# A change to a kernel

A Trainium2 kernel in raw Bass. Each change is traced through the code before it is run; then its result is given, and at the end why.

## The inputs

The reference program's inputs, by name, type and shape:

~~~text
x: float32 [32, 112, 256]
ctx_1024: float32 [32, 375, 256]
L0_attn_norm_w: float32 [256]
L0_attn_norm_b: float32 [256]
L0_attn_qkv_w: float32 [768, 256]
L0_attn_qkv_b: float32 [768]
L0_attn_proj_w: float32 [256, 256]
L0_attn_proj_b: float32 [256]
L0_xattn_w_cq: float32 [256]
L0_xattn_b_cq: float32 []
L0_xattn_w_c: float32 [256]
L0_xattn_b_c: float32 []
L0_xattn_w_q: float32 [256]
L0_xattn_b_q: float32 []
L0_xattn_W_l: float32 [256, 1024]
L0_xattn_b_l: float32 [256]
L0_ffn_gate_w: float32 [8, 256]
L0_ffn_correction_bias: float32 [8]
L0_ffn_Wg: float32 [8, 256, 128]
L0_ffn_Wu: float32 [8, 256, 128]
L0_ffn_Wd: float32 [8, 128, 256]
L0_ffn_Wg_s: float32 [256, 128]
L0_ffn_Wu_s: float32 [256, 128]
L0_ffn_Wd_s: float32 [128, 256]
~~~

## The kernel

This version passes the check below. Parts that the changes do not touch are left out, as marked.

~~~python
from contextlib import ExitStack
import numpy as np
import concourse.bass as bass
from concourse import mybir
F32 = mybir.dt.float32
F32R = mybir.dt.float32r
ALU = mybir.AluOpType
ACT = mybir.ActivationFunctionType
AX = mybir.AxisListType.X
P = 128
STREAMS = 4
LN_EPS = 1e-5
NEXP = 8
# ... lines 14 to 17 left out
def is_first(g):
    return isinstance(g, int) and g == 0
def f32(ap):
    return ap.bitcast(F32)
def decoder_layer(nc, x, ctx, ctx_t, norm_w, norm_b, qkv_wt, qk_b, v_b, proj_wt, proj_b, w_cq, b_cq, w_c, b_c,
                  w_q, b_q, wl_t, b_l, gate_t, corr, wg, wu, wd, wg_s, wu_s, wd_s, ident_in, tri8_in,
                  tri4_in, diag_in, out):
    B, L, D = x.shape
    S = ctx.shape[1]
    KB = D // P
    I = wg.shape[2]
# ... lines 29 to 32 left out
    TOK = G * L
# ... lines 34 to 37 left out
    NE = NEXP + 1
    assert D == 256 and I == P and NSB * SB == S and NG2 * FFN_TOKENS == NT and NG2 % 2 == 1
    x2_dram = nc.dram_tensor("x2_scratch", (NT, D), F32, kind="Internal").ap()
    cw_dram = nc.dram_tensor("cw_scratch", (2, NEXP, FFN_TOKENS), F32, kind="Internal").ap()
# ... lines 42 to 46 left out
    with outer:
        bank = [outer.enter_context(nc.psum_tensor(f"bank{n}", [P, 512], F32)) for n in range(8)]
# ... lines 49 to 51 left out
        def osb(name, shape, dt=F32):
            return outer.enter_context(nc.sbuf_tensor(name, shape, dt))
        def osem(name):
            return outer.enter_context(nc.semaphore(name))
        T = FFN_TILES
        assert T == G and FFN_TOKENS >= TOK and KB * TOK >= 2 * KB * I + D
        h_bank = bank[6:8]
        x2b = osb("x2b", [L, G, D])
        h3 = osb("h3", [P, T, D])
        x2n = osb("x2n", [P, T, D])
        h3_hi0, h3_lo0 = osb("h3_hi0", [P, KB, FFN_TOKENS], F32R), osb("h3_lo0", [P, KB, FFN_TOKENS], F32R)
        shared_hi, shared_lo = osb("shared_hi", [P, KB * TOK], F32R), osb("shared_lo", [P, KB * TOK], F32R)
        mhalf2, eps2 = osb("mhalf2", [P, T]), osb("eps2", [P, T])
        gate_f = osb("gate_f", [P, KB, NEXP])
        gate = osb("gate", [P, KB, 2 * NEXP], F32R)
        corr_w = osb("corr_w", [P, NEXP])
        tri8, tri4 = osb("tri8", [P, 8, 8]), osb("tri4", [P, 4, 4])
        lgt = osb("lgt", [2 * NEXP, FFN_TOKENS])
        st3, mv3, r3a, r3 = osb("st3", [P, T, 6]), osb("mv3", [P, T, 2]), osb("r3a", [P, T]), osb("r3", [P, T])
        x2n_in, half_ok = osem("norm_x2_in"), osem("mhalf_set")
        st3_ok, mv3_ok, r3a_ok, r3_ok, h3_ok = osem("ln3_stats"), osem("ln3_moments"), osem("ln3_var_eps"), osem("ln3_rstd"), osem("h3_ready")
        t_h3, h3_hi_ok, h3_lo_ok = osem("h3_transposed"), osem("h3_hi_ready"), osem("h3_lo_ready")
        shared_in, shared_hi_ok, shared_lo_ok = osem("shared_expert_in"), osem("shared_expert_hi"), osem("shared_expert_lo")
        gate_in, gate_hi_ok, gate_ok = osem("gate_in"), osem("gate_hi"), osem("gate_ready")
        wk_in = osem("routing_constants_in")
        lg_mm, lgt_ok = osem("logits_product"), osem("logits_copied")
        t_lg, lg2_ok, lg_ok, eneg_ok = osem("logits_transposed"), osem("logits_halves"), osem("logits_ready"), osem("logits_exp")
        route = osem("routing_step")
        t_cw, cwt_ok, cw_st = osem("cw_transposed"), osem("cw_copied"), osem("cw_stored")
        gu_mm = osem("gate_up_product")
        w01_in, w01_hi_ok, w01_lo_ok = osem("experts01_in"), osem("experts01_hi"), osem("experts01_lo")
        wqkv_hi, wqkv_lo = osb("wqkv_hi", [P, KB, 3 * D], F32R), osb("wqkv_lo", [P, KB, 3 * D], F32R)
        w_f01 = osb("w_f01", [P, 2, 2 * KB * I + D])
        assert 2 * KB * I + D == 3 * D and KB == 2
        lg2 = osb("lg2", [P, T, 2 * NEXP])
        lg, den, score, scorec, choice, wsel, cw = (osb(n, [P, T, NEXP]) for n in ("lg", "den", "score", "scorec", "choice", "wsel", "cw"))
        gsum, grank, gmask = (osb(n, [P, T, 4]) for n in ("gsum", "grank", "gmask"))
        g_gt, g_eq = osb("g_gt", [P, T, 4, 4]), osb("g_eq", [P, T, 4, 4])
        e_gt, e_eq = osb("e_gt", [P, T, 8, 8]), osb("e_eq", [P, T, 8, 8])
        erank, wsum, winv = osb("erank", [P, T, NEXP]), osb("wsum", [P, T]), osb("winv", [P, T])
        cwt = osb("cwt", [NEXP, FFN_TOKENS])
        ctxf = osb("ctxf", [P, G, NSB, D])
        xt_all, res_all = osb("xt", [P, G, D]), osb("res", [P, G, D])
# ... lines 95 to 100 stand in the diff
        sg = [xt_all[:, 2 * b:2 * b + 2, :].rearrange("p g d -> p (g d)") for b in range(2)]
        af = [res_all[:, 2 * b:2 * b + 2, :].rearrange("p g d -> p (g d)") for b in range(2)]
        wx_in = [osem(f"expert{e}_in") for e in range(NEXP)]
        cw_in, cw_rest_in = osem("cw_early_in"), osem("cw_rest_in")
        sg_ok, sgw_ok, af_ok, a_hi_ok, a_lo_ok = osem("silu_ready"), osem("silu_weighted"), osem("act_ready"), osem("act_hi"), osem("act_lo")
        ROUTE_STEPS = 23
        ORDER = [NEXP] + list(range(NEXP))
        x2_g = x2_dram.rearrange("(t p) d -> p t d", p=P)
        GU = 2 * KB * I
        def gate_up_weights(w):
            return w[:, 0:GU].rearrange("p (h k n) -> p h k n", h=2, k=KB)
# ... lines 112 to 119 left out
        def h3_high(act, g, h3_hi):
            for k in range(KB):
                act.wait_ge(t_h3, KB * g + k + 1)
                act.activation(h3_hi[:, k, :], h_bank[k][:, :], ACT.Copy).then_inc(h3_hi_ok, 1)
# ... lines 124 to 140 left out
        def normalise3(dve, g):
# ... lines 142 to 145 left out
            for t in range(T):
                dve.tensor_scalar(h3[:, t, :], x2n[:, t, :], mv3[:, t, 0:1], r3[:, t:t + 1], ALU.subtract,
                                  ALU.mult).then_inc(h3_ok, 1)
        def h3_low(dve, g, h3_hi, h3_lo):
            for k in range(KB):
                dve.wait_ge(h3_hi_ok, KB * g + k + 1)
                dve.tensor_tensor(h3_lo[:, k, :], h_bank[k][:, :], f32(h3_hi[:, k, :]), ALU.subtract).then_inc(h3_lo_ok, 1)
        def logits(pe, g, h3_hi, h3_lo, b):
            pe.wait_ge(h3_lo_ok, KB * (g + 1))
            for k in range(KB):
                pe.matmul(b[0:2 * NEXP, :], gate[:, k, :], h3_lo[:, k, :], start=(k == 0), stop=False)
                last = pe.matmul(b[0:2 * NEXP, :], gate[:, k, :], h3_hi[:, k, :], start=False, stop=(k == KB - 1))
            last.then_inc(lg_mm, 1)
        def copy_logits(act, g, b):
            act.wait_ge(lg_mm, g + 1)
            act.activation(lgt[:, :], b[0:2 * NEXP, :], ACT.Copy).then_inc(lgt_ok, 1)
        def turn_logits(pe, g):
            for t in range(T):
                last = pe.transpose(h_bank[1][:, t * 2 * NEXP:(t + 1) * 2 * NEXP], lgt[:, t * P:(t + 1) * P],
                                    ident[0:2 * NEXP, 0:2 * NEXP])
            last.then_inc(t_lg, 1)
        def turn_cw(pe, g, b):
            pe.wait_ge(route, ROUTE_STEPS * (g + 1))
            for t in range(T):
                last = pe.transpose(b[0:NEXP, t * P:(t + 1) * P], cw[:, t, :], ident[:, :])
# ... lines 171 to 174 left out
        def copy_cw(act, g, b):
# ... lines 176 to 178 left out
            act.activation(cwt[:, :], b[0:NEXP, :], ACT.Copy).then_inc(cwt_ok, 1)
        def sum_logits(dve, g):
            dve.wait_ge(t_lg, g + 1)
            dve.tensor_copy(lg2[:, :, :], h_bank[1][:, 0:T * 2 * NEXP].rearrange("p (t n) -> p t n", t=T)).then_inc(lg2_ok, 1)
            dve.wait_ge(lg2_ok, g + 1)
            dve.tensor_tensor(lg[:, :, :], lg2[:, :, 0:NEXP], lg2[:, :, NEXP:2 * NEXP], ALU.add).then_inc(lg_ok, 1)
# ... lines 185 to 194 left out
        def route_groups(dve, g):
# ... lines 196 to 201 left out
            step(dve.tensor_tensor(scorec[:, :, :], score[:, :, :], corr_w[:, :].unsqueeze(1).to_broadcast([P, T, NEXP]), ALU.add))
# ... lines 203 to 206 left out
            step(dve.tensor_tensor(g_eq[:, :, :, :], g_eq[:, :, :, :], tri4[:, :, :].unsqueeze(1).to_broadcast([P, T, 4, 4]), ALU.mult))
# ... lines 208 to 210 left out
            step(dve.tensor_tensor(choice[:, :, :].rearrange("p t (a b) -> p t a b", b=2), halves,
                                   gmask[:, :, :].unsqueeze(3).to_broadcast([P, T, 4, 2]), ALU.mult))
        def route_experts(dve, g):
# ... lines 214 to 217 left out
            step(dve.tensor_tensor(e_eq[:, :, :, :], e_eq[:, :, :, :], tri8[:, :, :].unsqueeze(1).to_broadcast([P, T, 8, 8]), ALU.mult))
# ... lines 219 to 221 left out
            step(dve.tensor_tensor(wsel[:, :, :], score[:, :, :], erank[:, :, :], ALU.mult))
# ... lines 223 to 225 left out
            step(dve.tensor_tensor(wsel[:, :, :], wsel[:, :, :], winv[:, :].unsqueeze(2).to_broadcast([P, T, NEXP]), ALU.mult))
            step(dve.tensor_scalar(cw[:, :, :], wsel[:, :, :], EXPERT_SCALE, None, ALU.mult))
        with ExitStack() as c1:
            def sb(name, shape, dt=F32):
                return c1.enter_context(nc.sbuf_tensor(name, shape, dt))
            def sem(name):
                return c1.enter_context(nc.semaphore(name))
            v_bank = bank[6:8]
            z_bank = bank[4:6]
            m_bank = bank[6]
            t_bank = bank[7]
            tmp_all = sb("tmp", [P, G, 512])
# ... lines 238 to 244 stand in the diff
            nw, nb, nwq = sb("nw", [P, KB]), sb("nb", [P, KB]), sb("nwq", [P, KB])
            qk_rows = sb("qk_rows", [P, 2 * D], F32R)
            two_ones = sb("two_ones", [P, L], F32R)
            v_bias, v_bias0 = sb("v_bias", [P, KB]), sb("v_bias0", [P, KB])
# ... lines 249 to 273 left out
            cw_flat = cw_wide0[:, :, :].rearrange("p e t -> p (e t)")
# ... lines 275 to 283 left out
            assert GU + D == (KB + 1) * D
            q2c = sb("q2c", [P, G, KB])
            cb = ctw
            w_in, wp_in, wl_in, x_in = sem("qkv_weights_in"), sem("proj_weights_in"), sem("l_weights_in"), sem("x_in")
            early_in, late_in = sem("early_constants_in"), sem("late_constants_in")
            cx_in = [sem(f"context{j}_in") for j in range(G)]
            wide = sem("nb_widened")
            nwq_ok, qk_bias_ok = sem("q_norm_scale"), sem("qk_bias_sum")
            w_split, wp_hi_ok, wp_lo_ok = sem("qkv_weights_split"), sem("proj_weights_hi"), sem("proj_weights_lo")
            wl_hi_ok, wl_lo_ok = sem("l_weights_hi"), sem("l_weights_lo")
            bias_mm, vbias_mm, bias_ok = sem("bias_product"), sem("v_bias_product"), sem("bias_ready")
            consts = sem("constants_set")
            st1_ok, mv1_ok, ln1_step = sem("ln1_stats"), sem("ln1_moments"), sem("ln1_scalars")
            hh_ok, res0_ok, res_ok = sem("hh_ready"), sem("residual_scaled"), sem("residual_ready")
            t_h, h_hi_ok, h_lo_ok = sem("h_transposed"), sem("h_hi_ready"), sem("h_lo_ready")
            rows_set, rows_ok = sem("bias_rows_set"), sem("bias_rows_ready")
            qk_mm, qk_ok = sem("qk_product"), sem("qk_copied")
            v_mm, v_ok = sem("v_product"), sem("v_ready")
            sc_mm, smx_ok, exp_ok, sinv_ok = sem("scores_product"), sem("scores_max"), sem("scores_exp"), sem("scores_inv_sum")
            w_hi_ok, w_lo_ok = sem("probs_hi_ready"), sem("probs_lo_ready")
            g_mm, g_ok = sem("probs_proj_product"), sem("probs_proj_copied")
            ao_mm, x1_ok, st2_ok, mv2_ok = sem("attention_out"), sem("x1_ready"), sem("ln2_stats"), sem("ln2_moments")
            r2a_ok, r2_ok, c_ok, x1b_ok = sem("ln2_var_eps"), sem("ln2_rstd"), sem("c_ready"), sem("x1_biased")
            rdot_ok = sem("row_term_ready")
            t_c, ct_ok, c_hi_ok, c_lo_ok = sem("c_transposed"), sem("ct_ready"), sem("c_hi_ready"), sem("c_lo_ready")
            ctw01_ok, ctw23_ok = sem("c_weighted_by_act"), sem("c_weighted_by_dve")
            s_mm, smx2_ok, exp2_ok, sinv2_ok = sem("similarity"), sem("sim_max"), sem("sim_exp"), sem("sim_inv_sum")
            m4_ok = sem("row_max_ready")
            t_a, at_ok = sem("a_transposed"), sem("a_columns_ready")
            c2q_mm, c2q_ok = sem("c2q_product"), sem("c2q_copied")
            t_x, x_hi_ok, x_lo_ok = sem("c2q_transposed"), sem("c2q_hi_ready"), sem("c2q_lo_ready")
            x3_ok, x3_hi_ok, x3_lo_ok = sem("c_c2q_ready"), sem("c_c2q_hi_ready"), sem("c_c2q_lo_ready")
            t_m, mneg_ok, mexp_ok, minv_ok, mrow_ok = sem("m_transposed"), sem("m_max"), sem("m_exp"), sem("m_inv_sum"), sem("b_att_rows")
            b_mm, cb_ok = sem("b_att_widened"), sem("c_times_b_att")
            q2c_ok, wz_ok, wz_hi_ok, wz_lo_ok = sem("q2c_ready"), sem("c_weights_ready"), sem("c_weights_hi"), sem("c_weights_lo")
            z_mm, x2_ok = sem("z_product"), sem("x2_ready")
            b_sum_ok = sem("b_sum_ready")
# ... lines 321 to 328 left out
            def _(sp):
# ... lines 330 to 346 left out
                def load_shared():
# ... lines 348 to 350 left out
                    sp.dma_start(shared_f[:, GU:GU + D], wd_s).then_inc(shared_in, 16)
                def load_first_experts():
                    for e in range(2):
                        for half, w in enumerate((wg, wu)):
                            sp.dma_start(gate_up_weights(w_f01[:, e, :])[:, half, :, :], w[e].rearrange("(k p) n -> p k n", p=P)).then_inc(w01_in, 16)
                        sp.dma_start(w_f01[:, e, GU:GU + D], wd[e]).then_inc(w01_in, 16)
                def group(i, last):
# ... lines 358 to 384 left out
                    if last:
                        for j in range(STAGED):
                            sp.wait_ge(c2q_mm, G * i + j + 1)
                            for half, w in enumerate((wg, wu)):
                                sp.dma_start(gate_up_weights(w_staged[j])[:, half, :, :],
                                             w[DONE + j].rearrange("(k p) n -> p k n", p=P)).then_inc(wx_in[DONE + j], 16)
                            sp.dma_start(w_staged[j][:, GU:GU + D], wd[DONE + j]).then_inc(wx_in[DONE + j], 16)
# ... lines 392 to 395 left out
                        sp.dma_start(cw_wide0[:, 0:EARLY, :], cw_dram[0][0:EARLY, :].partition_broadcast(P)).then_inc(cw_in, 16)
                        sp.dma_start(cw_wide0[:, EARLY:NEXP, :], cw_dram[0][EARLY:NEXP, :].partition_broadcast(P)).then_inc(cw_rest_in, 16)
# ... lines 398 to 419 left out
            def _(pe):
# ... lines 421 to 457 left out
                def group(i, last_group):
                    ev = [G * i + j + 1 for j in range(G)]
                    def qk_product(j):
# ... lines 461 to 467 left out
                        pe.matmul(bank[j][0:L, :], two_ones[:, :], qk_rows[:, :], start=False, stop=True).then_inc(qk_mm, 1)
                    def gate_up_early(n, w_hi, w_lo):
                        for half, dst in enumerate((bank[n], bank[2 + n])):
                            for k in range(KB):
                                last = mm3(pe, dst[:, :], gate_up_weights(w_hi)[:, half, k, :], gate_up_weights(w_lo)[:, half, k, :],
                                           h3_hi0[:, k, :], h3_lo0[:, k, :], k == 0, k == KB - 1)
                            last.then_inc(gu_mm, 1)
# ... lines 475 to 491 left out
                    def probs_proj(j):
                        if j == 0 and is_first(i):
                            pe.wait_ge(wp_lo_ok, 1)
                        pe.wait_ge(w_lo_ok, ev[j])
# ... lines 496 to 636 left out
                    z_x3(3)
                    if last_group:
                        pe.wait_ge(shared_lo_ok, 1)
                        pe.wait_ge(x3_ok, ev[G - 1])
                        gate_up_early(0, shared_hi[:, 0:GU + D], shared_lo[:, 0:GU + D])
# ... lines 642 to 655 stand in the diff
                    group(i, False)
                group(NGRP - 1, True)
            @block.scalar
            def _(act):
                def residual(g):
# ... lines 661 to 667 left out
                def wz_high(g, j):
                    act.wait_ge(wz_ok, G * g + j + 1)
                    act.activation(wz_hi[:, j, :, :], wz[:, j, :, :], ACT.Copy).then_inc(wz_hi_ok, 1)
                def h_high(j):
                    act.wait_ge(t_h, j + 1)
                    act.activation(h_hi[:, :, j * L:(j + 1) * L], bank[j][:, 0:KB * L].rearrange("p (k t) -> p k t", k=KB),
                                   ACT.Copy).then_inc(h_hi_ok, 1)
                def h_high_pair(g, q):
                    act.wait_ge(t_h, G * g + 2 * q + 2)
                    act.activation(h_hi[:, :, 2 * q * L:(2 * q + 2) * L], t_bank[:, 0:2 * KB * L].rearrange("p (k t) -> p k t", k=KB),
                                   ACT.Copy).then_inc(h_hi_ok, 2)
                def group(i, last):
                    ev = [G * i + j + 1 for j in range(G)]
                    def qk_copy(j):
                        act.wait_ge(qk_mm, ev[j])
                        act.activation(qg[j][0:L, :], bank[j][0:L, :], ACT.Copy).then_inc(qk_ok, 1)
                    def exps(j):
                        act.wait_ge(smx_ok, ev[j])
                        for half in range(KB):
                            n = slice(half * D, (half + 1) * D)
                            e = act.activation(bank[j][:, n], bank[j][:, n], ACT.Exp, bias=smx[:, j, half:half + 1],
                                               accum_out=ssum[:, j, half:half + 1])
                        e.then_inc(exp_ok, 1)
                    def probs_high(j):
                        act.wait_ge(sinv_ok, ev[j])
                        for half in range(KB):
                            n = slice(half * D, (half + 1) * D)
                            w = act.activation(op_hi[j][:, n], bank[j][:, n], ACT.Copy, scale=sinv[:, j, half:half + 1])
                        w.then_inc(w_hi_ok, 1)
# ... lines 697 to 702 left out
                    def probs_proj_copy(j):
                        act.wait_ge(g_mm, ev[j])
                        act.activation(qg[j][:, :], bank[j][:, :], ACT.Copy).then_inc(g_ok, 1)
                    def ct_copy(j):
                        act.wait_ge(t_c, ev[j])
                        act.activation(ct[:, j, :, :], bank[j][:, 0:KB * L].rearrange("p (k t) -> p k t", k=KB), ACT.Copy).then_inc(ct_ok, 1)
# ... lines 709 to 715 left out
                    def c_high():
                        act.wait_ge(ct_ok, ev[G - 1])
                        act.activation(c_hi[:, :, :, :], ct[:, :, :, :], ACT.Copy).then_inc(c_hi_ok, 1)
                    def exp_similarity(j):
                        act.wait_ge(smx2_ok, ev[j])
                        act.activation(tmp[j][0:L, 0:S], bank[j][0:L, 0:S], ACT.Exp, bias=smx2[:, j:j + 1],
                                       accum_out=ssum2[:, j:j + 1]).then_inc(exp2_ok, 1)
                    def c2q_copy(j):
                        act.wait_ge(c2q_mm, ev[j])
                        act.wait_ge(sinv2_ok, ev[j])
                        act.activation(tmp[j][0:L, 0:D], bank[j][0:L, 0:D], ACT.Copy, scale=sinv2[:, j:j + 1]).then_inc(c2q_ok, 1)
                    def x_high(j):
                        act.wait_ge(t_x, ev[j])
                        act.activation(op_hi[j][:, 0:KB * L], bank[j][:, 0:KB * L], ACT.Copy).then_inc(x_hi_ok, 1)
                    def x3_high(j):
                        act.wait_ge(x3_ok, ev[j])
                        act.activation(op_hi[j][:, KB * L:2 * KB * L], tmp[j][:, D:D + KB * L], ACT.Copy).then_inc(x3_hi_ok, 1)
                    def a_columns(j):
                        act.wait_ge(t_a, ev[j])
                        act.activation(at[j], bank[j][0:SB, 0:NSB * L], ACT.Copy).then_inc(at_ok, 1)
                    def wl_high(part):
# ... lines 737 to 739 left out
                        act.activation(wl_hi[:, n, :], wl_f[:, KB + part * KB:KB + (part + 1) * KB, :], ACT.Copy).then_inc(wl_hi_ok, 1)
# ... lines 741 to 752 left out
                    if is_first(i):
                        act.wait_ge(wp_in, 16)
                        act.activation(wp_hi[:, :, :], wp_f[:, :, :], ACT.Copy).then_inc(wp_hi_ok, 1)
                    if last:
                        act.wait_ge(shared_in, 48)
                        act.activation(shared_hi[:, 0:GU + D], shared_f[:, :], ACT.Copy).then_inc(shared_hi_ok, 1)
# ... lines 759 to 781 left out
                    if last:
                        act.wait_ge(w01_in, 96)
                        act.activation(wqkv_hi[:, 0, :], w_f01[:, 0, :], ACT.Copy).then_inc(w01_hi_ok, 1)
                    probs_proj_copy(3)
                    if last:
                        copy_logits(act, 0, h_bank[1])
                        act.activation(wqkv_hi[:, 1, :], w_f01[:, 1, :], ACT.Copy).then_inc(w01_hi_ok, 1)
# ... lines 789 to 816 left out
                    x_high(2)
                    x3_high(1)
                    x_high(3)
                    x3_high(2)
# ... lines 821 to 826 stand in the diff
                        act.activation(op_hi0[:, :], af[0][:, :], ACT.Copy).then_inc(a_hi_ok, 1)
                        copy_cw(act, 0, h_bank[1])
                        act.wait_ge(gu_mm, 3)
                        act.activation(sg[1][:, :], bank[1][:, :], ACT.Silu).then_inc(sg_ok, 1)
# ... lines 831 to 836 left out
                for k in range(KB):
                    for n, scale in qkv_parts:
                        act.activation(wqkv_hi[:, k, n], wqkv_f[:, k, n], ACT.Copy, scale=scale[:, k:k + 1]).then_inc(w_split, 1)
# ... lines 840 to 847 left out
            def _(pool):
                def ln1_scalars(g):
# ... lines 850 to 863 left out
                    step(pool.tensor_tensor(row[2], var, row[1], ALU.mult))
                    step(pool.tensor_tensor(row[3], row[2], row[1], ALU.mult))
                    step(pool.tensor_tensor(row[4], row[3], eps[:, :], ALU.add))
                    step(pool.tensor_tensor(row[5], row[4], mhalf[:, :], ALU.pow))
                    step(pool.tensor_tensor(row[6], row[5], row[1], ALU.mult))
                    step(pool.tensor_tensor(row[7], row[1], one[:, :], ALU.add))
                    step(pool.tensor_tensor(row[8], mean, row[1], ALU.mult))
                    step(pool.tensor_tensor(row[9], row[8], mone[:, :], ALU.mult))
# ... lines 872 to 875 left out
                def wz_low(g, j):
                    pool.wait_ge(wz_hi_ok, G * g + j + 1)
                    pool.tensor_tensor(wz_lo[:, j, :, :], wz[:, j, :, :], f32(wz_hi[:, j, :, :]), ALU.subtract).then_inc(wz_lo_ok, 1)
                def group(i, last):
# ... lines 880 to 888 left out
                    if last:
                        pool.wait_ge(shared_hi_ok, 1)
                        pool.tensor_tensor(shared_lo[:, 0:GU + D], shared_f[:, :], f32(shared_hi[:, 0:GU + D]), ALU.subtract).then_inc(shared_lo_ok, 1)
# ... lines 892 to 896 left out
                    def w01_low(e):
                        pool.wait_ge(w01_hi_ok, e + 1)
                        pool.tensor_tensor(wqkv_lo[:, e, :], w_f01[:, e, :], f32(wqkv_hi[:, e, :]), ALU.subtract).then_inc(w01_lo_ok, 1)
# ... lines 900 to 910 left out
                    pool.tensor_tensor(c_lo[:, :, :, :], ct[:, :, :, :], f32(c_hi[:, :, :, :]), ALU.subtract).then_inc(c_lo_ok, 1)
                    if is_first(i):
                        pool.wait_ge(late_in, 16 * LATE_LOADS)
                    for j in range(G):
                        pool.wait_ge(c_ok, ev[j])
                        if j == 0:
                            pool.wait_ge(x2_st, 16 * (i + 1))
# ... lines 918 to 923 stand in the diff
                with pool.Fori(1, NGRP - 1) as i:
                    group(i, False)
                group(NGRP - 1, True)
            @block.vector
            def _(dve):
# ... lines 929 to 939 left out
                def normalise_h(g):
# ... lines 941 to 943 left out
                    for j in range(G):
                        dve.tensor_scalar(hh[:, j, :], xt[:, j, :], mv1[:, j, 0:1], ln1[:, 6, j:j + 1], ALU.subtract,
                                          ALU.mult).then_inc(hh_ok, 1)
# ... lines 947 to 951 left out
                def h_low(j):
                    dve.wait_ge(h_hi_ok, j + 1)
                    t = slice(j * L, (j + 1) * L)
                    dve.tensor_tensor(h_lo[:, :, t], bank[j][:, 0:KB * L].rearrange("p (k t) -> p k t", k=KB),
                                      f32(h_hi[:, :, t]), ALU.subtract).then_inc(h_lo_ok, 1)
                def h_low_pair(g, q):
                    dve.wait_ge(h_hi_ok, G * g + 2 * q + 2)
                    t = slice(2 * q * L, (2 * q + 2) * L)
                    dve.tensor_tensor(h_lo[:, :, t], t_bank[:, 0:2 * KB * L].rearrange("p (k t) -> p k t", k=KB),
                                      f32(h_hi[:, :, t]), ALU.subtract).then_inc(h_lo_ok, 2)
                def group(i, last):
                    ev = [G * i + j + 1 for j in range(G)]
                    def score_max(j):
                        dve.wait_ge(sc_mm, ev[j])
                        dve.reduce_max(smx[:, j, :], bank[j][:, :].rearrange("p (h k) -> p h k", h=KB), AX, negate=True).then_inc(smx_ok, 1)
# ... lines 967 to 969 left out
                    def probs_low(j):
                        dve.wait_ge(w_hi_ok, ev[j])
                        for half in range(KB):
                            n = slice(half * D, (half + 1) * D)
                            w = dve.scalar_tensor_tensor(op_lo[j][:, n], bank[j][:, n], sinv[:, j, half:half + 1], f32(op_hi[j][:, n]),
                                                         ALU.mult, ALU.subtract)
                        w.then_inc(w_lo_ok, 1)
                    def x1_sum(j):
                        dve.wait_ge(ao_mm, ev[j])
                        dve.tensor_tensor(x1[:, j, :], bank[j][0:L, 0:D], res[:, j, :], ALU.add).then_inc(x1_ok, 1)
# ... lines 980 to 984 left out
                    def c_rows(j):
                        dve.wait_ge(r2_ok, ev[j])
                        dve.wait_ge(mv2_ok, ev[j])
                        dve.tensor_scalar(c[:, j, :], x1[:, j, :], mv2[:, j, 0:1], r2[:, j:j + 1], ALU.subtract, ALU.mult).then_inc(c_ok, 1)
                    def x_low(j):
                        dve.wait_ge(x_hi_ok, ev[j])
                        dve.tensor_tensor(op_lo[j][:, 0:KB * L], bank[j][:, 0:KB * L], f32(op_hi[j][:, 0:KB * L]),
                                          ALU.subtract).then_inc(x_lo_ok, 1)
                    def x3_product(j):
                        dve.wait_ge(x_hi_ok, ev[j])
                        dve.tensor_tensor(tmp[j][:, D:D + KB * L].rearrange("p (k t) -> p k t", k=KB),
                                          bank[j][:, 0:KB * L].rearrange("p (k t) -> p k t", k=KB), ct[:, j, :, :], ALU.mult).then_inc(x3_ok, 1)
                    def x3_low(j):
                        dve.wait_ge(x3_hi_ok, ev[j])
                        dve.tensor_tensor(op_lo[j][:, KB * L:2 * KB * L], tmp[j][:, D:D + KB * L], f32(op_hi[j][:, KB * L:2 * KB * L]),
                                          ALU.subtract).then_inc(x3_lo_ok, 1)
                    def c_weighted(j):
                        dve.wait_ge(ct_ok, ev[j])
                        for k in range(KB):
                            w = dve.tensor_scalar(ctw[:, j, k, :], ct[:, j, k, :], wcq[:, k:k + 1], wq[:, k:k + 1], ALU.mult, ALU.add)
# ... lines 1005 to 1009 left out
                    def wz_low_last(j):
                        dve.wait_ge(wz_hi_ok, ev[j])
                        dve.tensor_tensor(wz_lo[:, j, :, :], wz[:, j, :, :], f32(wz_hi[:, j, :, :]), ALU.subtract).then_inc(wz_lo_ok, 1)
                    def wl_low(part):
                        dve.wait_ge(wl_hi_ok, part + 1)
                        n = slice(part * KB, (part + 1) * KB)
                        dve.tensor_tensor(wl_lo[:, n, :], wl_f[:, KB + part * KB:KB + (part + 1) * KB, :], f32(wl_hi[:, n, :]), ALU.subtract).then_inc(wl_lo_ok, 1)
# ... lines 1017 to 1022 left out
                    def sim_max(j):
                        dve.wait_ge(s_mm, ev[j])
                        dve.reduce_max(smx2[:, j:j + 1], bank[j][0:L, 0:S], AX, negate=True).then_inc(smx2_ok, 1)
# ... lines 1026 to 1042 left out
                    if is_first(i):
                        dve.wait_ge(wp_hi_ok, 1)
                        dve.tensor_tensor(wp_lo[:, :, :], wp_f[:, :, :], f32(wp_hi[:, :, :]), ALU.subtract).then_inc(wp_lo_ok, 1)
# ... lines 1046 to 1056 left out
                    if is_first(i):
                        dve.wait_ge(gate_in, 16)
                        dve.tensor_copy(gate[:, :, 0:NEXP], gate_f[:, :, :]).then_inc(gate_hi_ok, 1)
                        dve.wait_ge(gate_hi_ok, 1)
                        dve.tensor_tensor(gate[:, :, NEXP:2 * NEXP], gate_f[:, :, :], f32(gate[:, :, 0:NEXP]), ALU.subtract).then_inc(gate_ok, 1)
# ... lines 1062 to 1119 left out
                    dve.scalar_tensor_tensor(m4[:, :], rdot[:, :], b_sum[:, 0:1], smx2[:, :], ALU.add,
                                             ALU.subtract).then_inc(m4_ok, G)
# ... lines 1122 to 1137 left out
                    dve.tensor_scalar(mrow[:, :], mexp[:, :], minv[:, 0:1], None, ALU.mult).then_inc(mrow_ok, 1)
# ... lines 1139 to 1151 left out
                    if last:
                        route_experts(dve, 0)
                        dve.wait_ge(gu_mm, 2)
                        dve.wait_ge(sg_ok, 1)
                        dve.tensor_tensor(af[0][:, :], bank[2][:, :], sg[0][:, :], ALU.mult).then_inc(af_ok, 1)
                    dve.wait_ge(b_mm, i + 1)
                    b_wide = m_bank[:, 0:TOK].rearrange("p (g t) -> p g t", g=G)
                    for k in range(KB):
                        w = dve.tensor_tensor(cb[:, :, k, :], ct[:, :, k, :], b_wide, ALU.mult)
# ... lines 1161 to 1167 left out
                    else:
# ... lines 1169 to 1172 left out
                        wz_low_last(1)
                        wz_sum(3)
                        wz_low_last(2)
                        wz_low_last(3)
                        x2_sum(i, 0)
# ... lines 1178 to 1183 stand in the diff
                dve.memset(mone[:, :], -1.0).then_inc(consts, 1)
                dve.memset(mhalf2[:, :], -0.5).then_inc(half_ok, 1)
                dve.memset(eps2[:, :], LN_EPS).then_inc(half_ok, 1)
                dve.memset(held[:, 0:1], 0.0).then_inc(x2_st, 16)
# ... lines 1188 to 1200 left out
                dve.tensor_scalar(nwq[:, :], nw[:, :], ATT_SCALE, None, ALU.mult).then_inc(nwq_ok, 1)
# ... lines 1202 to 1204 left out
                for k in range(KB):
                    for n, scale in qkv_parts:
                        dve.scalar_tensor_tensor(wqkv_lo[:, k, n], wqkv_f[:, k, n], scale[:, k:k + 1], f32(wqkv_hi[:, k, n]),
                                                 ALU.mult, ALU.subtract).then_inc(w_split, 1)
# ... lines 1209 to 1213 left out
                dve.tensor_scalar(qk_bias[:, 0:D], qk_bias[:, 0:D], ATT_SCALE, None, ALU.mult).then_inc(bias_ok, 1)
# ... lines 1215 to 1217 left out
                dve.tensor_tensor(qk_rows[0:2, :], qk_bias[0:2, :], f32(qk_row_hi[:, :]), ALU.subtract).then_inc(rows_set, 1)
# ... lines 1219 to 1226 left out
        with ExitStack() as c2:
            def sb(name, shape, dt=F32):
                return c2.enter_context(nc.sbuf_tensor(name, shape, dt))
            def sem(name):
                return c2.enter_context(nc.semaphore(name))
# ... lines 1232 to 1239 stand in the diff
            cw_wide = [cw_wide0, sb("cw_wide1", [P, NEXP, FFN_TOKENS])]
            a_hi = [op_hi0] + [sb(f"a_hi{b}", [P, FFN_TOKENS], F32R) for b in range(1, AHEAD + 1)]
# ... lines 1242 to 1248 stand in the diff
            @block.sync
            def _(sp):
                def load_x2(g, p):
                    sp.dma_start(x2t[p][:, :, :], x2_g[:, bass.ds(T * g, T), :]).then_inc(x2_in[p], 16)
                def spread_early(p):
                    sp.dma_start(cw_wide[p][:, 0:EARLY, :], cw_dram[p][0:EARLY, :].partition_broadcast(P)).then_inc(cw_in, 16)
                def spread_rest(p):
                    sp.dma_start(cw_wide[p][:, EARLY:NEXP, :], cw_dram[p][EARLY:NEXP, :].partition_broadcast(P)).then_inc(cw_rest_in, 16)
# ... lines 1257 to 1266 left out
                def load_expert(e):
                    for half, w in enumerate((wg, wu)):
                        sp.dma_start(gate_up_weights(w_f[e])[:, half, :, :], w[e].rearrange("(k p) n -> p k n", p=P)).then_inc(wx_in[e], 16)
                    sp.dma_start(w_f[e][:, GU:GU + D], wd[e]).then_inc(wx_in[e], 16)
                for e in range(DONE + STAGED, NEXP):
# ... lines 1272 to 1293 left out
            @block.tensor
            def _(pe):
                def gate_up(g, p, n):
                    e, b = ORDER[n], (p + n) % 2
                    if n >= 2 or not is_first(g):
                        pe.wait_ge(af_ok, NE * g + n - 1)
                    if is_first(g) and n > DONE:
                        pe.wait_ge(w_lo_ok, n - DONE)
                    for half, dst in enumerate((g_bank[b], u_bank[b])):
                        for k in range(KB):
                            last = mm3(pe, dst[:, :], gate_up_weights(w_hi[e])[:, half, k, :], gate_up_weights(w_lo[e])[:, half, k, :], h3_hi[p][:, k, :],
                                       h3_lo[p][:, k, :], k == 0, k == KB - 1)
                        last.then_inc(gu_mm, 1)
                def down(g, n):
                    e, b = ORDER[n], n % (AHEAD + 1)
                    pe.wait_ge(a_lo_ok, NE * g + n + 1)
                    if n == 0 and not is_first(g):
                        pe.wait_ge(out_ok, 2 * g)
                    for t in range(T):
                        s = slice(t * P, (t + 1) * P)
                        last = mm3(pe, y_bank[t // 2][:, (t % 2) * D:(t % 2 + 1) * D], a_hi[b][:, s], a_lo[b][:, s], w_hi[e][:, GU:GU + D],
                                   w_lo[e][:, GU:GU + D], n == 0 and t % 2 == 0, n == NE - 1, skip_group_check=True)
# ... lines 1316 to 1326 stand in the diff
                        elif not is_first(g):
# ... lines 1328 to 1338 stand in the diff
                    group(2 * it + 1, 1, False)
                    group(2 * it + 2, 0, False)
                group(NG2 - 2, 1, False)
                group(NG2 - 1, 0, True)
                for n in range(NE - AHEAD, NE):
                    down(NG2 - 1, n)
            @block.scalar
            def _(act):
                def split_high(n):
                    e = ORDER[n]
                    act.wait_ge(wx_in[e], 48)
                    act.activation(w_hi[e][:, :], w_f[e][:, :], ACT.Copy).then_inc(w_hi_ok, 1)
                def expert(g, p, n):
                    b = (p + n) % 2
                    act.wait_ge(gu_mm, 2 * (NE * g + n) + 1)
                    act.activation(sg[b][:, :], g_bank[b][:, :], ACT.Silu).then_inc(sg_ok, 1)
                def act_high(g, p, n):
# ... lines 1356 to 1377 stand in the diff
                    group(2 * it + 1, 1, False)
                    group(2 * it + 2, 0, False)
                group(NG2 - 2, 1, False)
                group(NG2 - 1, 0, True)
            @block.gpsimd
            def _(pool):
                def expert(g, p, n):
                    b = (p + n) % 2
                    pool.wait_ge(sg_ok, NE * g + n + 1)
                    if n == 1:
                        pool.wait_ge(cw_in, 16 * (g + 1))
                    if n == 1 + EARLY:
                        pool.wait_ge(cw_rest_in, 16 * (g + 1))
                    pool.tensor_tensor(sg[b][:, :], sg[b][:, :], cw_wide[p][:, ORDER[n], :], ALU.mult).then_inc(sgw_ok, 1)
# ... lines 1392 to 1398 stand in the diff
                    group(2 * it + 1, 1, False)
                    group(2 * it + 2, 0, False)
                group(NG2 - 2, 1, False)
                group(NG2 - 1, 0, True)
            @block.vector
            def _(dve):
                def product(g, p, n):
                    b = (p + n) % 2
                    dve.wait_ge(gu_mm, 2 * (NE * g + n) + 2)
                    if n == 0:
                        dve.wait_ge(sg_ok, NE * g + 1)
                    else:
                        dve.wait_ge(sgw_ok, NEXP * g + n)
                    dve.tensor_tensor(af[b][:, :], u_bank[b][:, :], sg[b][:, :], ALU.mult).then_inc(af_ok, 1)
                def act_low(g, p, n):
                    b = n % (AHEAD + 1)
                    dve.wait_ge(a_hi_ok, NE * g + n + 1)
                    dve.tensor_tensor(a_lo[b][:, :], af[(p + n) % 2][:, :], f32(a_hi[b][:, :]), ALU.subtract).then_inc(a_lo_ok, 1)
                def finish(g, p, nth):
                    dve.wait_ge(y_mm, g + 1)
                    dve.wait_ge(x2_in[p], 16 * nth)
                    for q in range(2):
                        x2q = x2t[p][:, 2 * q:2 * q + 2, :]
                        dve.tensor_tensor(x2q, y_bank[q][:, :].rearrange("p (t d) -> p t d", t=2), x2q, ALU.add).then_inc(out_ok, 1)
                def split_low(n):
                    e = ORDER[n]
                    dve.wait_ge(w_hi_ok, n - DONE)
                    dve.tensor_tensor(w_lo[e][:, :], w_f[e][:, :], f32(w_hi[e][:, :]), ALU.subtract).then_inc(w_lo_ok, 1)
# ... lines 1427 to 1436 stand in the diff
                        if n == 1 and not is_first(g):
                            finish(g - 1, 1 - p, nth)
                        if not last:
                            if n == 1:
                                h3_low(dve, g + 1, h3_hi[1 - p], h3_lo[1 - p])
                            if n == 0 and not is_first(g):
# ... lines 1443 to 1452 stand in the diff
                    group(2 * it + 1, 1, it + 1, False)
                    group(2 * it + 2, 0, it + 1, False)
                group(NG2 - 2, 1, NG2 // 2, False)
                group(NG2 - 1, 0, NG2 // 2, True)
# ... lines 1457 to 1461 left out
    D = a["x"].shape[2]
# ... lines 1463 to 1484 left out
~~~

## The check

Each version is built for the chip and then run in the instruction-level simulator with its race detector on. The run must end, and the outputs must be finite and agree with the reference within bounds. A version can fail by a data race, a semaphore race, a deadlock, NaN or inf, wrong values, a read of memory that it has not written, or a refusal by the build. The simulator fills memory that was never written with NaN and refuses most reads of bytes that still belong to an earlier tile.

## Change 1, to the kernel above

~~~diff
--- before.py
+++ after.py
@@ -95,6 +95,8 @@
         op_hi0, op_lo0 = osb("op_hi0", [P, 512], F32R), osb("op_lo0", [P, 512], F32R)
         cw_wide0 = osb("cw_wide0", [P, NEXP, FFN_TOKENS])
         silu_warm = osb("silu_warm", [P, 1])
+        w2_hi, w2_lo = osb("w2_hi", [P, 2 * KB * I + D], F32R), osb("w2_lo", [P, 2 * KB * I + D], F32R)
+        w_hi_ok, w_lo_ok = osem("expert_hi"), osem("expert_lo")
         DONE, EARLY, STAGED = 2, 2, 4
         assert 2 * KB * I + D == NSB * D and STAGED == G and G * KB * S + KB * TOK <= NEXP * FFN_TOKENS and 2 * D == FFN_TOKENS
         w_staged = [ctxf[:, j, :, :].rearrange("p b d -> p (b d)") for j in range(STAGED)]
@@ -238,7 +240,7 @@
             assert 2 * NSB == 3 * KB
             wqkv_f = ctxf[:, 2:4, :, :].rearrange("p g b d -> p (g b d)").rearrange("p (k n) -> p k n", k=KB)
             wl_f = sb("wl_f", [P, 4 * KB, D])
-            wp_hi, wp_lo = sb("wp_hi", [P, KB, D], F32R), sb("wp_lo", [P, KB, D], F32R)
+            wp_hi, wp_lo = (w[:, 0:KB * D].rearrange("p (k n) -> p k n", k=KB) for w in (w2_hi, w2_lo))
             wl_hi, wl_lo = sb("wl_hi", [P, 2 * KB, D], F32R), sb("wl_lo", [P, 2 * KB, D], F32R)
             wz = tmp_all[:, :, :].rearrange("p g (k n) -> p g k n", k=KB)
             wz_hi, wz_lo = sb("wz_hi", [P, G, KB, D], F32R), sb("wz_lo", [P, G, KB, D], F32R)
@@ -642,14 +644,14 @@
                         turn_cw(pe, 0, h_bank[1])
                         pe.wait_ge(w01_lo_ok, 1)
                         gate_up_early(1, wqkv_hi[:, 0, :], wqkv_lo[:, 0, :])
+                        pe.wait_ge(af_ok, 1)
+                        pe.wait_ge(w01_lo_ok, 2)
+                        gate_up_early(0, wqkv_hi[:, 1, :], wqkv_lo[:, 1, :])
                         pe.wait_ge(cwt_ok, 1)
                         pe.wait_ge(cb_ok, i + 1)
                         turn_h3(pe, 1)
                         for j in range(G):
                             z_c(i, j)
-                        pe.wait_ge(af_ok, 1)
-                        pe.wait_ge(w01_lo_ok, 2)
-                        gate_up_early(0, wqkv_hi[:, 1, :], wqkv_lo[:, 1, :])
                 pe.wait_ge(w_split, QKV_SPLITS)
                 group(0, False)
                 with pe.Fori(1, NGRP - 1) as i:
@@ -821,6 +823,8 @@
                     x3_high(3)
                     if last:
                         act.activation(silu_warm[:, :], mhalf2[:, 0:1], ACT.Silu)
+                        act.wait_ge(wx_in[DONE], 48)
+                        act.activation(w2_hi[:, :], w_staged[0][:, :], ACT.Copy).then_inc(w_hi_ok, 1)
                         act.wait_ge(gu_mm, 1)
                         act.activation(sg[0][:, :], bank[0][:, :], ACT.Silu).then_inc(sg_ok, 1)
                         act.wait_ge(af_ok, 1)
@@ -918,6 +922,11 @@
                         pool.tensor_tensor(x2b[:, j, :], x1[:, j, :], bl_wide[:, :], ALU.add).then_inc(x1b_ok, 1)
                     if last:
                         w01_low(1)
+                        pool.wait_ge(w_hi_ok, 1)
+                        pool.tensor_tensor(w2_lo[:, :], w_staged[0][:, :], f32(w2_hi[:, :]), ALU.subtract).then_inc(w_lo_ok, 1)
+                        pool.wait_ge(sg_ok, 2)
+                        pool.wait_ge(cw_in, 16)
+                        pool.tensor_tensor(sg[1][:, :], sg[1][:, :], cw_wide0[:, 0, :], ALU.mult).then_inc(sgw_ok, 1)
                 pool.wait_ge(consts, 4)
                 ln1_scalars(0)
                 group(0, False)
@@ -1178,6 +1187,9 @@
                         dve.wait_ge(a_hi_ok, 1)
                         dve.tensor_tensor(op_lo0[:, :], af[0][:, :], f32(op_hi0[:, :]), ALU.subtract).then_inc(a_lo_ok, 1)
                         x2_sum(i, 1)
+                        dve.wait_ge(gu_mm, 4)
+                        dve.wait_ge(sgw_ok, 1)
+                        dve.tensor_tensor(af[1][:, :], bank[3][:, :], sg[1][:, :], ALU.mult).then_inc(af_ok, 1)
                 dve.memset(mhalf[:, :], -0.5).then_inc(consts, 1)
                 dve.memset(eps[:, :], LN_EPS).then_inc(consts, 1)
                 dve.memset(one[:, :], 1.0).then_inc(consts, 1)
@@ -1232,8 +1244,8 @@
             g_bank, u_bank, y_bank = bank[0:2], bank[2:4], bank[4:6]
             AHEAD = 2
             w_f = [None] * DONE + w_staged + [sb(f"w_f{e}", [P, GU + D]) for e in range(DONE + STAGED, NEXP)]
-            w_hi = [wqkv_hi[:, e, :] for e in range(DONE)] + [sb(f"w_hi{e}", [P, GU + D], F32R) for e in range(DONE, NEXP)] + [shared_hi]
-            w_lo = [wqkv_lo[:, e, :] for e in range(DONE)] + [sb(f"w_lo{e}", [P, GU + D], F32R) for e in range(DONE, NEXP)] + [shared_lo]
+            w_hi = [wqkv_hi[:, e, :] for e in range(DONE)] + [w2_hi] + [sb(f"w_hi{e}", [P, GU + D], F32R) for e in range(DONE + 1, NEXP)] + [shared_hi]
+            w_lo = [wqkv_lo[:, e, :] for e in range(DONE)] + [w2_lo] + [sb(f"w_lo{e}", [P, GU + D], F32R) for e in range(DONE + 1, NEXP)] + [shared_lo]
             x2t = [sb(f"x2t{p}", [P, T, D]) for p in range(2)]
             h3_hi = [h3_hi0, sb("h3_hi1", [P, KB, FFN_TOKENS], F32R)]
             h3_lo = [h3_lo0, sb("h3_lo1", [P, KB, FFN_TOKENS], F32R)]
@@ -1242,7 +1254,6 @@
             a_lo = [op_lo0] + [sb(f"a_lo{b}", [P, FFN_TOKENS], F32R) for b in range(1, AHEAD + 1)]
             x2_in = [sem(f"x2_{p}_in") for p in range(2)]
             out_st = sem("out_stored")
-            w_hi_ok, w_lo_ok = sem("expert_hi"), sem("expert_lo")
             y_mm, out_ok = sem("down_product"), sem("out_ready")
             out_g = out.rearrange("b l d -> (b l) d").rearrange("(t p) d -> p t d", p=P)
             block = c2.enter_context(nc.Block())
@@ -1316,11 +1327,12 @@
                     if n == NE - 1:
                         last.then_inc(y_mm, 1)
                 def group(g, p, last):
+                    late = 1 if is_first(g) else 0
                     for n in range(NE):
                         if not is_first(g) or n > DONE:
                             gate_up(g, p, n)
                         if not last:
-                            if n == 3:
+                            if n == 3 + late:
                                 pe.wait_ge(lgt_ok, g + 2)
                         if n >= AHEAD:
                             down(g, n - AHEAD)
@@ -1328,11 +1340,11 @@
                             down(g - 1, NE + n - AHEAD)
                         if n == 1 and not last and not is_first(g):
                             turn_h3(pe, g + 1)
-                        if n == 6 and not last:
+                        if n == 6 + late and not last:
                             turn_cw(pe, g + 1, h_bank[0])
-                        if n == 2 and not last:
+                        if n == 2 + late and not last:
                             logits(pe, g + 1, h3_hi[1 - p], h3_lo[1 - p], h_bank[0])
-                        if n == 3 and not last:
+                        if n == 3 + late and not last:
                             turn_logits(pe, g + 1)
                 group(0, 0, False)
                 with pe.Fori(0, NG2 // 2 - 1) as it:
@@ -1356,22 +1368,23 @@
                     act.wait_ge(af_ok, NE * g + n + 1)
                     act.activation(a_hi[n % (AHEAD + 1)][:, :], af[(p + n) % 2][:, :], ACT.Copy).then_inc(a_hi_ok, 1)
                 def group(g, p, last):
+                    late = 1 if is_first(g) else 0
                     for n in range(NE):
                         if not is_first(g) or n >= DONE:
                             expert(g, p, n)
-                        if is_first(g) and 1 <= n and n + 2 < NE:
+                        if is_first(g) and 1 < n and n + 2 < NE:
                             split_high(n + 2)
                         if not last:
                             if n == 1:
                                 h3_high(act, g + 1, h3_hi[1 - p])
-                            if n == 6:
+                            if n == 6 + late:
                                 copy_cw(act, g + 1, h_bank[0])
                         if not is_first(g) or n >= 1:
                             act_high(g, p, n)
                         if not last:
-                            if n == 2:
+                            if n == 2 + late:
                                 copy_logits(act, g + 1, h_bank[0])
-                            if n == 3:
+                            if n == 3 + late:
                                 exp_logits(act, g + 1)
                 group(0, 0, False)
                 with act.Fori(0, NG2 // 2 - 1) as it:
@@ -1392,7 +1405,7 @@
                 def group(g, p, last):
                     if not last and not is_first(g):
                         rstd3(pool, g + 1)
-                    for n in range(1, NE):
+                    for n in range(2 if is_first(g) else 1, NE):
                         expert(g, p, n)
                 group(0, 0, False)
                 with pool.Fori(0, NG2 // 2 - 1) as it:
@@ -1427,10 +1440,9 @@
                 def group(g, p, nth, last):
                     if not last and not is_first(g):
                         moments3(dve, g + 1)
+                    late = 1 if is_first(g) else 0
                     for n in range(NE):
-                        if is_first(g) and n == 1:
-                            split_low(n + 2)
-                        if not is_first(g) or n >= 1:
+                        if not is_first(g) or n >= DONE:
                             product(g, p, n)
                         if is_first(g) and 1 < n and n + 2 < NE:
                             split_low(n + 2)
@@ -1443,10 +1455,10 @@
                                 normalise3(dve, g + 1)
                         if not is_first(g) or n >= 1:
                             act_low(g, p, n)
-                        if n == 3 and not last:
+                        if n == 3 + late and not last:
                             sum_logits(dve, g + 1)
                             route_groups(dve, g + 1)
-                        if n == 4 and not last:
+                        if n == 4 + late and not last:
                             route_experts(dve, g + 1)
                 group(0, 0, None, False)
                 with dve.Fori(0, NG2 // 2 - 1) as it:
~~~

### Trace

1. The diff, in order.
 - Outer scope: new SBUF `w2_hi`, `w2_lo` [128, 768] F32R, and outer semaphores bound to `w_hi_ok`, `w_lo_ok`.
 - c1: `wp_hi`, `wp_lo` become views of the first 512 columns of `w2_hi`, `w2_lo`.
 - PE, last group: `gate_up_early(0, wqkv_hi[:, 1, :], ...)` moves ahead of `cwt_ok`, `cb_ok`, `turn_h3`, `z_c`; banks 0 and 2.
 - ACT, last group: waits `wx_in[DONE]`, copies `w_staged[0]` to `w2_hi`, increments `w_hi_ok`.
 - Pool, last group: `w2_lo` after `w_hi_ok` 1, then weights `sg[1]`, incrementing `sgw_ok`.
 - DVE, last group: `af[1]` from bank 3 and `sg[1]`.
 - c2: expert 2 of `w_hi`/`w_lo` is w2; the c2 binding of `w_hi_ok`, `w_lo_ok` is deleted.
 - PE, ACT, Pool and DVE, group 0 of c2: `late` shifts the routing steps by one; expert 2's split and the n = 1 product and weighting are dropped.

2. Does the moved PE block deadlock or overwrite a live bank? It waits `af_ok` 1 and `w01_lo_ok` 2. DVE makes `af_ok` 1 after `route_experts`, `gu_mm` 2 and `sg_ok` 1, before its `b_mm` wait. ACT makes `sg_ok` 1 after `wx_in[DONE]` 48 and `gu_mm` 1. The wait right before those DMAs is only on `c2q_mm`. `af_ok` 1 means bank 2 is read, and through `sg_ok` bank 0 as well. `gu_mm` still reads shared 1, 2; expert 0: 3, 4; expert 1: 5, 6. Closed.

3. DVE's new product: `dve.wait_ge(gu_mm, 4)` is expert 0's up half in bank 3, and `sgw_ok` 1 follows Pool's wait on `sg_ok` 2. PE's moved block writes banks 0 and 2, ACT reads bank 1. The pairs use separate banks. `af[1]` is `res_all[:, 2:4]`, whose printed reader `x1_sum` is earlier on DVE. No collision there.

4. The `late` schedule in group 0 of c2. PE n=3: `gate_up` waits `af_ok` 2, then `logits` after `down(0, 1)`. ACT n=3: `act_high`, then `copy_logits` on `lg_mm` 2. PE n=4: waits `lgt_ok` 2, then `turn_logits`. DVE n=4: `sum_logits`; ACT n=4: `exp_logits`. DVE n=5: `route_experts`; PE n=7: `turn_cw` on `route` 46; ACT n=7: `copy_cw`. Group 1's `turn_h3` at n=1 follows `gate_up`'s wait for `af_ok` 9, which needs `sg_ok` 9 from ACT n=8, after `copy_cw`. The order is acyclic, and a middle trip (`late` 0) keeps the old one.

5. Counts intended for the splits: phase 1 gives 1, then `split_high(4)` to `split_high(8)` give 2 to 6, and `gate_up` n=3 wants 1, n=8 wants 6. The arithmetic agrees if both names denote a fresh semaphore. So: which semaphore do the names denote where each line is built?

6. The added line binds `w_hi_ok, w_lo_ok = osem("expert_hi"), osem("expert_lo")`. Later, inside `with ExitStack() as c1:`, the unchanged line reads `w_hi_ok, w_lo_ok = sem("probs_hi_ready"), sem("probs_lo_ready")`. A Python `with` opens no scope, and both lines stand in the body of `decoder_layer`. The second binding replaces the first before any engine body runs. The deleted c2 line was what formerly rebound the names for phase 2. So every use in both phases now means the attention probability semaphores.

7. Values in phase 1: `probs_high(j)` does `w.then_inc(w_hi_ok, 1)` for four j per group. After group 0 it stands at 4; on reaching the last group at 4(NGRP-1) or more. Pool's new line `pool.wait_ge(w_hi_ok, 1)` was therefore met long before, in group 0, and orders nothing in the last group.

8. What Pool then does: after the `c_ok` adds and `w01_low(1)` it issues `pool.tensor_tensor(w2_lo[:, :], w_staged[0][:, :], f32(w2_hi[:, :]), ALU.subtract)`. Pool's printed waits here reach only `c_ok`, `x2_st` and `w01_hi_ok` 2. ACT writes `w2_hi` only after `x3_high(3)`, which follows the similarity, c2q and `x_high` work. No semaphore orders ACT's write with Pool's read; the Trainium skill's overview says engines run in parallel and meet only through semaphores. Pool's read and ACT's write of `w2_hi` are unordered.

9. The same instruction reads `w_staged[0]`, which is `ctxf[:, 0]`. SP writes it by DMA after `c2q_mm` G*i+1, completing on `wx_in[2]`. Pool never waits on `wx_in[2]`; it was to inherit that through ACT's `w_hi_ok`. That is a second unordered pair, DMA write against Pool read. The Trainium skill's DMA page makes the full completion semaphore the only proof of landing.

10. Does Pool also read unwritten bytes? `wp_hi` covered columns 0:512 of `w2_hi` in group 0; columns 512:768 have ACT's late copy as their only printed writer. Running early, Pool would meet NaN fill there, a read of memory that the kernel has not written. This is a consequence of the same missing order.

11. Phase 2: PE's `wait_ge(w_lo_ok, 1)` and DVE's `split_low` wait on `w_hi_ok` 2 use handles released with c1. Whether the builder objects, or hands the same number to a c2 semaphore, is not shown. If the old count remains, those waits pass at once and `split_low` races with `split_high` as well.

12. Remaining: Pool's skipped n=1 in c2 drops the `cw_in` wait for group 0, but Pool waited `cw_in` 16 in phase 1 and n=3 still waits `cw_rest_in`. `wp_hi` as a view is fully written in group 0 and its `probs_proj` readers precede `g_mm`, which ACT waits on through `probs_proj_copy`. Phase 1 space grows by 2 x 3072 - 2 x 2048 = 2048 bytes per partition; left-out lines prevent a total.

13. Weighing: the rebinding in step 6 is certain on every schedule and leaves two unordered pairs in the last group, steps 8 and 9. The unwritten read of step 10 stems from the same missing order and is the nearest rival; a build refusal over released handles is possible but unsupported. The forecast is a data race on `w2_hi` and `w_staged[0]` between Pool, ACT and the DMA.

Verdict before the run: it fails with a data race (chance of passing: 4 in 100).

### Result

The version failed with a data race.

~~~text
RaceCondition: Single-core race (core 0)
READ(ctxf) without proper synchronization with prior op WRITE(ctxf) that updates expert2_in to 16, but this READ only waited on expert2_in >= 0. The prior op is SDMA packets on HWDGE queue of SP (qSPDynamicHW) engines 0,1,2,3,4,5,6,7,8,9,10,11,12,13,14,15 (#110 on engine 0).
Prior Instruction I-204 :  SP DMACopy wait:S[c2q_product]>=29 out=[dt.float32@ctxf_set:[[3072, 128], [128, 2], [1, 128]]] in=[dt.float32@in_wg_set+65536:[[128, 128], [16384, 2], [1, 128]]] queue=qSPDynamicHW mode=Copy oob_is_err=True cce_op=AluOpType.bypass single_packet=False ant_dge_precooked=True  update:S[expert2_in]+=16
Current Instruction I-2004 :  PL TensorTensor wait:S[probs_hi_ready]>=1 out=[dt.float32r@w2_lo_set:[[768, 128], [1, 768]]] in=[dt.float32@ctxf_set:[[3072, 128], [1, 768]], dt.float32@w2_hi_set:[[768, 128], [1, 768]]] op=AluOpType.subtract  update:S[probs_lo_ready]++1
~~~

## Trying a fix

Steps 6, 7 and 9 found this: I-2004's wait names `probs_hi_ready`, its update `probs_lo_ready`, so it waited on `expert2_in` >= 0 while I-204 writes `ctxf`. A repair must give the expert semaphores outer names that c1 leaves alone, and restore phase 2's binding.

~~~diff
--- before.py
+++ after.py
@@ -97,5 +97,5 @@
         silu_warm = osb("silu_warm", [P, 1])
         w2_hi, w2_lo = osb("w2_hi", [P, 2 * KB * I + D], F32R), osb("w2_lo", [P, 2 * KB * I + D], F32R)
-        w_hi_ok, w_lo_ok = osem("expert_hi"), osem("expert_lo")
+        expert_hi_ok, expert_lo_ok = osem("expert_hi"), osem("expert_lo")
         DONE, EARLY, STAGED = 2, 2, 4
         assert 2 * KB * I + D == NSB * D and STAGED == G and G * KB * S + KB * TOK <= NEXP * FFN_TOKENS and 2 * D == FFN_TOKENS
@@ -825,5 +825,5 @@
                         act.activation(silu_warm[:, :], mhalf2[:, 0:1], ACT.Silu)
                         act.wait_ge(wx_in[DONE], 48)
-                        act.activation(w2_hi[:, :], w_staged[0][:, :], ACT.Copy).then_inc(w_hi_ok, 1)
+                        act.activation(w2_hi[:, :], w_staged[0][:, :], ACT.Copy).then_inc(expert_hi_ok, 1)
                         act.wait_ge(gu_mm, 1)
                         act.activation(sg[0][:, :], bank[0][:, :], ACT.Silu).then_inc(sg_ok, 1)
@@ -923,6 +923,6 @@
                     if last:
                         w01_low(1)
-                        pool.wait_ge(w_hi_ok, 1)
-                        pool.tensor_tensor(w2_lo[:, :], w_staged[0][:, :], f32(w2_hi[:, :]), ALU.subtract).then_inc(w_lo_ok, 1)
+                        pool.wait_ge(expert_hi_ok, 1)
+                        pool.tensor_tensor(w2_lo[:, :], w_staged[0][:, :], f32(w2_hi[:, :]), ALU.subtract).then_inc(expert_lo_ok, 1)
                         pool.wait_ge(sg_ok, 2)
                         pool.wait_ge(cw_in, 16)
@@ -1255,4 +1255,5 @@
             x2_in = [sem(f"x2_{p}_in") for p in range(2)]
             out_st = sem("out_stored")
+            w_hi_ok, w_lo_ok = expert_hi_ok, expert_lo_ok
             y_mm, out_ok = sem("down_product"), sem("out_ready")
             out_g = out.rearrange("b l d -> (b l) d").rearrange("(t p) d -> p t d", p=P)
~~~

Pool now waits for ACT's copy, which itself waited for `wx_in[DONE]` 48, so both unordered pairs close. Phase 2 continues from 1 and reaches 6 on each semaphore. `expert_lo` is raised by Pool and then DVE, but DVE waits on the later `sgw_ok` 1 first. Space and semaphore totals do not change. A fault in the shifted schedule or in left-out lines could still have been hidden. Chance of passing: 86 in 100.

The patched version passed the check.

The run confirms that the expert splits, on semaphores of their own, pass the whole check, the shifted phase 2 schedule included; the patched version was not run on a chip. The patch cures the fault: Pool now waits for ACT's copy, and through it for the DMAs. It gives up no part of the change. The try's "must" was too strict: by the printed code, other names for c1's probability semaphores would also leave the outer binding alone, and phase 2 would then need no rebinding (not run). The c2 rebinding serves every printed phase 2 use, so no other printed place needs mending.

## Why change 1 failed

The deciding rule is Python's, as the code uses it: a `with` opens no scope, so inside `decoder_layer` the last assignment before an engine body is built wins. Before the change the c2 line rebound both names after c1, and no expert split used them in phase 1. A chip could be harmed too: the Trainium skill's DMA page says only the full completion increment shows that data has landed, so Pool could subtract stale bytes (not run).

The trace in hindsight. The forecast before the run was right. Step 6 decided it, and step 9 named the very pair reported. Step 8's pair, ACT's write of `w2_hi` against Pool's read, is unordered by the same missing link, but the message does not name it. Step 11 left open whether the builder would refuse the released handles; the run shows that this version was built and stopped at the race, and what its phase 2 waits would then do was not shown. Step 10's unwritten read was not reported. The patched version gives the splits their own outer semaphores in both phases, and its pass agrees with the counts of step 5 and the order of step 4. Step 12 rightly formed no space total, as lines are left out.

To carry over. When a change moves the binding of a semaphore or a tile to an earlier line, whether or not it deletes the later binding, list every other assignment to that Python name between the new binding and its uses; the message's semaphore names, here `probs_hi_ready` on an expert split, show which binding won.
